# A change to a kernel

A Trainium2 kernel in raw Bass. Each change is traced through the code before it is run; then its result is given, and at the end why.

## The inputs

The reference program's inputs, by name, type and shape:

~~~text
x: float32 [8, 256, 256]
ctx_1024: float32 [8, 77, 256]
fside_BxS2_0: float32 [8, 77]
mask_BxS2_bk0: bool [8, 77]
g_xattn: float32 [4]
g_ffn: float32 [4]
L0_xattn_Wq: float32 [256, 256]
L0_xattn_bq: float32 [256]
L0_xattn_Wk: float32 [256, 256]
L0_xattn_bk: float32 [256]
L0_xattn_Wv: float32 [256, 256]
L0_xattn_bv: float32 [256]
L0_ffn_gate_w: float32 [8, 256]
L0_ffn_gate_bias: float32 [8]
L0_ffn_w1: float32 [8, 256, 256]
L0_ffn_w3: float32 [8, 256, 256]
L0_ffn_w2: float32 [8, 256, 256]
L0_ffn_sw1: float32 [512, 256]
L0_ffn_sw3: float32 [512, 256]
L0_ffn_sw2: float32 [256, 512]
L1_xattn_Wq: float32 [256, 256]
L1_xattn_Wk: float32 [256, 256]
L1_xattn_Wv: float32 [256, 256]
L1_xattn_Wo: float32 [256, 256]
L1_ffn_centroids: float32 [8, 256]
L1_ffn_ln_g: float32 [8, 256]
L1_ffn_ln_b: float32 [8, 256]
L1_ffn_w1: float32 [8, 256, 1024]
L1_ffn_b1: float32 [8, 1024]
L1_ffn_w2: float32 [8, 1024, 256]
L1_ffn_b2: float32 [8, 256]
L2_xattn_ln_x_g: float32 [256]
L2_xattn_ln_x_b: float32 [256]
L2_xattn_ln_l_g: float32 [256]
L2_xattn_ln_l_b: float32 [256]
L2_xattn_q_gamma: float32 [64]
L2_xattn_k_gamma: float32 [64]
L2_xattn_W_q: float32 [256, 256]
L2_xattn_W_kv: float32 [256, 512]
L2_xattn_W_out: float32 [256, 256]
L2_xattn_b_out: float32 [256]
L2_ffn_Ws1: float32 [256, 128]
L2_ffn_Ws2: float32 [128, 256]
L2_ffn_W1: float32 [8, 256, 128]
L2_ffn_W2: float32 [8, 128, 256]
L2_ffn_Wr: float32 [256, 8]
L3_xattn_Wq: float32 [256, 256]
L3_xattn_bq: float32 [256]
L3_xattn_Wkv: float32 [256, 512]
L3_xattn_bkv: float32 [512]
L3_xattn_Wp: float32 [256, 256]
L3_xattn_bp: float32 [256]
L3_ffn_Wg: float32 [256, 8]
L3_ffn_bg: float32 [8]
L3_ffn_We: float32 [8, 256, 256]
L3_ffn_be: float32 [8, 256]
~~~

## The kernel

This version passes the check below. Parts that the changes do not touch are left out, as marked.

~~~python
from contextlib import ExitStack
import concourse.bass as bass
import numpy as np
from concourse import mybir
F32 = mybir.dt.float32
BF16 = mybir.dt.bfloat16
I32 = mybir.dt.int32
U8 = mybir.dt.uint8
ALU = mybir.AluOpType
ACT = mybir.ActivationFunctionType
AX_X = mybir.AxisListType.X
P = 128
BATCH, SEQ, DIM = 8, 256, 256
TOKENS = BATCH * SEQ
TILES = TOKENS // P
TPB = SEQ // P
KD = DIM // P
KEYS = 77
CTX = BATCH * KEYS
EXPERTS = 8
# ... lines 21 to 34 left out
def is_step(i, n):
    return isinstance(i, int) and i == n
# ... lines 37 to 46 left out
def nth(ap, i):
    if isinstance(i, int):
        return ap[:, i, :]
    return ap[:, bass.ds(i, 1), :].rearrange("p a d -> p (a d)")
def span(i, width):
    return slice(i * width, (i + 1) * width) if isinstance(i, int) else bass.ds(i * width, width)
class Chip:
    def __init__(self, nc, ctx):
        self.nc, self.ctx = nc, ctx
        sb = self.sb
        self.x = sb("x_res", [P, TILES, DIM], F32)
        self.xnT = sb("xnT", [P, KD, TOKENS], F32)
        self.ident = sb("ident", [P, P], F32)
# ... lines 60 to 62 left out
        self.bank = ctx.enter_context(nc.psum_tensor("bank", [P, 8, 512], F32))
# ... lines 64 to 73 left out
    def sb(self, name, shape, dt):
        return self.ctx.enter_context(self.nc.sbuf_tensor(name, shape, dt))
class Logits:
    def __init__(self, chip):
        self.chip, self.taken = chip, 0
        self.weights = chip.sb("gate_weights", [P, KD, EXPERTS], F32)
        self.out = chip.bank[:, 0, 0:TILES * EXPERTS]
# ... lines 81 to 87 left out
        for _ in range(n):
# ... lines 89 to 95 left out
class Stage:
    def __init__(self, chip, name, ctx):
        self.chip, self.nc, self.name, self.ctx = chip, chip.nc, name, ctx
    def sb(self, name, shape, dt=F32):
        return self.ctx.enter_context(self.nc.sbuf_tensor(f"{self.name}_{name}", shape, dt))
    def sem(self, name):
        semaphore = self.nc.alloc_semaphore(name=f"{self.name}_{name}")
        self.chip.finished.append(semaphore)
        return semaphore
class LentStage(Stage):
    def __init__(self, chip, name, ctx, areas):
        super().__init__(chip, name, ctx)
        self.areas, self.used = areas, [0] * len(areas)
    def sb(self, name, shape, dt=F32):
# ... lines 110 to 121 left out
    def __init__(self, st, name, depth):
        self.depth = depth
        self.stats = st.sb(f"{name}_stats", [P, depth, 6])
        self.mv = st.sb(f"{name}_mv", [P, depth, 2])
        self.stats_done = st.sem(f"{name}_stats_done")
        self.ready = st.sem(f"{name}_moments_ready")
        self.passed = st.sem(f"{name}_passed")
# ... lines 129 to 134 left out
class Normed:
    def __init__(self, st, name, moments, again=False):
        self.constants, self.moments, self.again = st.chip.powers, moments, again
        self.shifted = st.sb(f"{name}_shifted", [P, moments.depth])
        self.rstd = st.sb(f"{name}_rstd", [P, moments.depth])
        self.widened = st.sem(f"{name}_widened")
        self.shifted_done = st.sem(f"{name}_shifted_done")
        self.rstd_ready = st.sem(f"{name}_rstd_ready")
        self.normed = st.sem(f"{name}_normed")
    def power(self, pool, t, u, n=1):
        at = slice(u, u + n)
# ... lines 146 to 160 left out
class NextNorm:
    def __init__(self, st, banks, keep=None, keep_again=None, affine=None, share=None, depth=2):
        self.chip, self.banks, self.depth = st.chip, banks, depth
        self.keep, self.keep_again, self.affine, self.share = keep, keep_again, affine, share
# ... lines 165 to 177 left out
        before = t - self.depth + 1
# ... lines 179 to 208 left out
        bank = self.banks[u % len(self.banks)]
# ... lines 210 to 218 left out
class AllTiles:
    def __init__(self, norm):
        self.norm, self.per = norm, norm.depth // 2
        self.groups = TILES // self.per
    def group(self, g):
        return [(t, t % self.norm.depth) for t in range(self.per * g, self.per * g + self.per)]
    def vector(self, dve, before=lambda g: None):
# ... lines 226 to 241 left out
class Loads:
    def __init__(self, chip, name):
        self.chip, self.at, self.copies = chip, 0, []
        self.loaded = chip.nc.alloc_semaphore(name=f"{name}_loaded")
# ... lines 246 to 259 left out
    def sync(self, sp):
        for room, dram in self.copies:
            sp.dma_start(room, dram).then_inc(self.loaded, 16)
# ... lines 263 to 273 left out
class Clearing:
    def __init__(self, st, scratch, strips, part=0, parts=1):
        slots = scratch.rows.rearrange("(p r) d -> p (r d)", p=P)
        size = slots.shape[1] // parts
        self.slots = slots[:, part * size:(part + 1) * size]
        self.strips, self.width = strips, size // strips
        self.zeros = st.sb("empty_rows", [P, self.width])
        self.zeros_ready, self.cleared = st.sem("zeros_ready"), st.sem("cleared")
    def vector(self, dve):
        dve.memset(self.zeros[:, :], 0.0).then_inc(self.zeros_ready, 1)
    def sync(self, sp, n):
        sp.wait_ge(self.zeros_ready, 1)
        sp.dma_start(self.slots[:, span(n, self.width)], self.zeros[:, :]).then_inc(self.cleared, 16)
# ... lines 287 to 293 left out
        st = Stage(chip, "begin", ctx)
# ... lines 295 to 304 left out
        block = ctx.enter_context(nc.Block())
        x_rows = a["x"].rearrange("(t p) d -> p t d", p=P)
        @block.sync
        def _(sp):
            for u in range(TILES // per):
                sp.dma_start(chip.x[:, u * per:(u + 1) * per, :],
                             x_rows[:, u * per:(u + 1) * per, :]).then_inc(x_loaded[u], 16)
            sp.dma_start(chip.ident[:, :], a["ident"]).then_inc(small_loaded, 16)
            for n, g in enumerate((a["g_xattn"], a["g_ffn"])):
                sp.dma_start(raw_gate[:, 4 * n:4 * n + 4], g.partition_broadcast(P)).then_inc(small_loaded, 16)
            sp.dma_start(chip.ctxT[:, :, :], load_rows(a["ctxT"])).then_inc(context_loaded, 16)
            ahead.sync(sp)
        @block.vector
        def _(dve):
            for n, value in enumerate((-0.5, LN_EPS, 1 + LN_EPS, LN_EPS ** 2)):
                dve.memset(chip.powers[:, n:n + 1], value).then_inc(powers_ready, 1)
            def arrived(g):
                dve.wait_ge(x_loaded[g], 16)
                dve.sem_inc(norm.x_updated, per)
            tiles.vector(dve, arrived)
            ahead.vector_values(dve)
        @block.gpsimd
        def _(pool):
            pool.wait_ge(powers_ready, 4)
            pool.wait_ge(small_loaded, 48)
            tiles.gpsimd(pool)
        @block.tensor
        def _(pe):
            pe.wait_ge(small_loaded, 48)
            tiles.tensor(pe, halves[0])
            pe.wait_ge(context_loaded, 16)
            ahead.tensor_keys(pe)
            tiles.tensor(pe, halves[1])
            ahead.tensor_values(pe)
        @block.scalar
        def _(act):
            act.wait_ge(small_loaded, 48)
            act.activation(chip.gate[:, :], raw_gate[:, :], ACT.Tanh).then_inc(gate_ready, 1)
            tiles.scalar(act, halves[0])
            ahead.scalar_keys(act)
            tiles.scalar(act, halves[1])
class ContextOfOneHead(Loads):
    HALF = CTX // 2
    def __init__(self, chip, a, ctx):
# ... lines 349 to 354 left out
        st = Stage(chip, "l0kv", ctx)
# ... lines 356 to 388 left out
def single_head_attention(chip, given, feed):
    nc = chip.nc
    with ExitStack() as ctx:
        st = Stage(chip, "l0x", ctx)
        bank = chip.bank
# ... lines 394 to 404 left out
        total = st.sb("total", [P, TPB])
        scale = st.sb("scale", [P, TPB])
        loaded, loads = given.loaded, given.start()
# ... lines 408 to 417 left out
        block = ctx.enter_context(nc.Block())
        @block.sync
        def _(sp):
            def chunk(i, u):
                feed.sync(sp, i, u)
                clearing.sync(sp, 2 * i + u)
            pairs(sp, feed.chunks, chunk)
            clearing.finish(sp)
# ... lines 426 to 544 left out
        def _(pool):
            def batch(b, ahead):
                for u in range(TPB):
                    norm.gpsimd(pool, TPB * b + u, u)
                for u in range(2):
                    feed.low(pool, b, u)
            batches(pool, batch)
HEADS, HEAD = 16, 16
# ... lines 553 to 556 left out
class HeadsAhead(Loads):
    HALF = CTX // 2
    def __init__(self, chip, a, layer):
# ... lines 560 to 581 left out
        sem = self.sem
# ... lines 583 to 585 left out
        self.bias_ready = sem("bias_ready")
    def sem(self, name):
        semaphore = self.chip.nc.alloc_semaphore(name=f"heads{self.layer}_{name}")
        self.sems.append(semaphore)
        return semaphore
# ... lines 591 to 611 left out
        self.bias_parts = [st.sb(f"bias_{n}", [P, CTX], BF16) for n in ("high", "mid")]
    def vector_bias(self, dve):
        bias, rows = self.bias, self.bias_rows
        high, mid = self.bias_parts
# ... lines 616 to 658 left out
def multi_head_attention(chip, given, layer, gate, norm_args, feed, clear=None, areas=()):
    nc = chip.nc
    key_bias = given.key_bias
    with ExitStack() as ctx:
        st = LentStage(chip, f"l{layer}x", ctx, areas)
        bank = chip.bank
# ... lines 665 to 673 left out
        v_parts = [st.sb(f"v_{n}", [KEYS, BATCH, HEADS * (HEAD + 1)], BF16) for n in ("high", "low")]
        v_now = [st.sb(f"v_{n}_now", [KEYS, HEADS * (HEAD + 1)], BF16) for n in ("high", "low")]
# ... lines 676 to 680 left out
        probsT = [st.sb(f"probsT_{n}", [KEYS, HEADS * P], BF16) for n in ("high", "low")]
# ... lines 682 to 715 left out
        width = GROUP * KEYS
        block = ctx.enter_context(nc.Block())
        @block.sync
        def _(sp):
            if clearing is not None:
                for n in range(clearing.strips):
                    clearing.sync(sp, n)
            feed.sync_all(sp)
            if clearing is not None:
                clearing.finish(sp)
# ... lines 726 to 890 left out
        def _(dve):
# ... lines 892 to 901 left out
            def copy_v(batches_of):
                for b in batches_of:
                    dve.wait_ge(v_projected, b + 1)
                    source = (o_bank if b % 2 == 0 else y_bank)[0:KEYS, 0:DIM].rearrange("p (h d) -> p h d", h=HEADS)
# ... lines 906 to 1013 left out
def latent_loads(chip, a):
    loads = Loads(chip, "l2x")
    pre = "L2_xattn_"
    loads.context = loads.place(a["context"].rearrange("(b k) d -> k b d", b=BATCH), BATCH, DIM, parts=KEYS)
    loads.context_g, loads.context_b = loads.place(a[pre + "ln_x_g"], KD), loads.place(a[pre + "ln_x_b"], KD)
    loads.b_out = loads.place(a[pre + "b_out"].partition_broadcast(P), DIM)
    loads.w_kv, loads.w_q, loads.w_out = (loads.weights(a[pre + n]) for n in ("W_kv", "W_q", "W_out"))
    loads.gammas = loads.place(None, 2)
# ... lines 1022 to 1027 left out
def latent_attention(chip, given):
    nc = chip.nc
    gate, both = 2, 2 * DIM
    with ExitStack() as ctx:
        st = Stage(chip, "l2x", ctx)
        bank = chip.bank
# ... lines 1034 to 1063 left out
        total = st.sb("total", [P, TPB * L2_HEADS])
        inverse = st.sb("inverse", [P, TPB * L2_HEADS])
        mixedT = st.sb("mixedT", [P, KD, SEQ])
        sem = st.sem
        loaded, loads, consts_ready = given.loaded, given.start(), sem("consts_ready")
# ... lines 1069 to 1090 left out
        block = ctx.enter_context(nc.Block())
# ... lines 1092 to 1390 left out
        def _(dve):
# ... lines 1392 to 1460 left out
            def invert_sums(b, i):
                dve.wait_ge(probs_ready, SH * b + 2 * i + 2)
                wait(dve, probs_normed, SH * b - SH + 2 * i + 2)
                dve.reciprocal(inverse[:, 2 * i:2 * i + 2], total[:, 2 * i:2 * i + 2]).then_inc(sums_inverted, 1)
            def update_x(t, u):
                dve.wait_ge(out_ready, t + 1)
                dve.wait_ge(x_biased, t + 1)
                dve.scalar_tensor_tensor(out=nth(chip.x, t), in0=y_bank[:, 0:DIM], scalar=chip.gate[:, gate:gate + 1],
                                         in1=nth(chip.x, t), op0=ALU.mult, op1=ALU.add).then_inc(norm.x_updated, 1)
# ... lines 1470 to 1522 left out
        def _(pool):
            def root(sums, ready, count, done):
                pool.wait_ge(ready, count)
                pool.tensor_tensor(sums[:, 2, :], sums[:, 1, :],
                                   chip.powers[0:sums.shape[0], 0:1].to_broadcast([sums.shape[0], sums.shape[2]]),
# ... lines 1528 to 1537 left out
            def place_context(b):
                wait(pool, scores_ready, SH * b - SH)
                k_now = slot_of(kT, b)
                for k in range(KD):
                    pool.tensor_copy(k_now[:, k * L2_KEYS:k * L2_KEYS + KEYS],
                                     c_kT[:, k, span(b, KEYS)]).then_inc(c_kT_placed, 1)
# ... lines 1544 to 1549 left out
            pool.wait_ge(loaded, 16 * loads)
# ... lines 1551 to 1560 left out
            def batch(b, ahead):
                normalise(b, 3)
                for u in range(TPB):
                    t = TPB * b + u
                    pool.tensor_tensor(nth(chip.x, t), nth(chip.x, t), b_out[:, :],
# ... lines 1566 to 1578 left out
                if not is_step(b, 0):
# ... lines 1580 to 1584 left out
class Chain:
    def __init__(self, eng, sem):
        self.eng, self.sem, self.count = eng, sem, 0
    def __call__(self, instruction):
        self.count += 1
# ... lines 1590 to 1597 stand in the diff
        self.high_ready = st.sem(f"{name}high_ready")
        self.low_ready = st.sem(f"{name}low_ready")
    def sync(self, sp, i, u):
        c = 2 * i + u
# ... lines 1602 to 1607 stand in the diff
        act.wait_ge(self.loaded[u], 16 * i + 16)
        act.activation(self.high_part[:, span(c, self.chunk)], self.staging[:, u, :],
                       ACT.Copy).then_inc(self.high_ready, 1)
    def low(self, eng, i, u):
        c = 2 * i + u
        eng.wait_ge(self.high_ready, c + 1)
        eng.tensor_tensor(self.low_part[:, span(c, self.chunk)], self.staging[:, u, :],
                          self.high_part[:, span(c, self.chunk)], ALU.subtract).then_inc(self.low_ready, 1)
# ... lines 1616 to 1624 left out
def pick_largest(dve, chain, values, order, picked, work, column):
    chain(dve.tensor_reduce(column[:, :], values[:, :, :], AX_X, ALU.max))
    chain(dve.tensor_tensor(work[:, :, :], values[:, :, :], wide(column), ALU.is_equal))
    chain(dve.tensor_tensor(work[:, :, :], work[:, :, :], tall(order), ALU.mult))
    chain(dve.tensor_reduce(column[:, :], work[:, :, :], AX_X, ALU.min))
    chain(dve.tensor_tensor(picked[:, :, :], tall(order), wide(column), ALU.is_equal))
HIDE = 1e30
def relu_square_experts(chip, a, ahead):
    nc = chip.nc
    gate = 4 + 2
    with ExitStack() as ctx:
        st = Stage(chip, "l2f", ctx)
        bank = chip.bank
        norm = NextNorm(st, [bank[:, n, :] for n in (6, 7)], depth=8)
        sb, sem = st.sb, st.sem
        ws1, ws2 = sb("Ws1", [P, KD, P]), sb("Ws2", [P, DIM])
        order, ones = sb("order", [P, EXPERTS]), sb("ones", [P, P])
# ... lines 1642 to 1645 left out
        blocks, width = 4, 512
# ... lines 1647 to 1650 left out
        loaded, logits_ready, routed, chained = sem("loaded"), sem("logits_ready"), sem("routed"), sem("chained")
# ... lines 1652 to 1656 left out
        y_ready, added = sem("y_ready"), sem("added")
# ... lines 1658 to 1664 left out
        with nc.Block() as block:
            @block.sync
            def _(sp):
                sp.dma_start(order[:, :], a["order"].partition_broadcast(P)).then_inc(loaded, 16)
                sp.dma_start(ws1[:, :, :], load_rows(a["L2_ffn_Ws1"])).then_inc(loaded, 16)
                sp.dma_start(ws2[:, :], a["L2_ffn_Ws2"]).then_inc(loaded, 16)
                sp.wait_ge(logits_ready, 1)
                ahead.sync(sp)
                def body():
                    def expert(e):
                        wait(sp, added, TILES * e)
# ... lines 1676 to 1681 left out
            def _(pe):
# ... lines 1683 to 1692 left out
                def body():
                    def expert(e):
                        pe.wait_ge(w_loaded, 32 * e + 32)
                        for n in range(blocks):
# ... lines 1697 to 1702 left out
                            for j in range(per):
                                wait(pe, added, TILES * e + n * per + j)
# ... lines 1705 to 1748 left out
            def _(pool):
                for n in range(blocks):
                    pool.wait_ge(relu_ready, n + 1)
                    pool.tensor_tensor(s_h[:, n, :], s_r[:, n, :], s_r[:, n, :], ALU.mult).then_inc(squared, 1)
                tiles.gpsimd(pool)
            @block.vector
            def _(dve):
                chain = Chain(dve, chained)
                chain(dve.memset(ones[:, :], 1.0))
                dve.wait_ge(loaded, 48)
                dve.wait_ge(logits_ready, 1)
                chain(dve.tensor_copy(logits[:, :, :], bank[:, 0, 0:TILES * EXPERTS].rearrange(
                    "p (t e) -> p t e", t=TILES)))
                pick_largest(dve, chain, logits, order, first, work, column)
# ... lines 1763 to 1766 left out
                chain(dve.tensor_tensor(second[:, :], second[:, :], top[:, :], ALU.subtract))
# ... lines 1768 to 1777 left out
                def body():
                    def expert(e):
                        for n in range(blocks):
# ... lines 1781 to 1783 left out
                            for j in range(per):
                                t = n * per + j
                                dve.wait_ge(y_ready, TILES * e + t + 1)
                                share = prob[:, t, e:e + 1] if isinstance(e, int) else prob[:, t, bass.ds(e, 1)]
                                dve.scalar_tensor_tensor(out=chip.x[:, t, :], in0=bank[:, 1, 0:DIM], scalar=share,
                                                         in1=chip.x[:, t, :], op0=ALU.mult,
                                                         op1=ALU.add).then_inc(added, 1)
                    steps(dve, EXPERTS, expert)
                if_routed(dve, body)
                def add(n):
                    for j in range(per):
                        t = per * n + j
                        dve.wait_ge(out_ready, t + 1)
                        dve.scalar_tensor_tensor(out=nth(chip.x, t), in0=out_bank[j % 2], scalar=chip.gate[:, gate:gate + 1],
                                                 in1=nth(chip.x, t), op0=ALU.mult, op1=ALU.add).then_inc(norm.x_updated, 1)
# ... lines 1799 to 1804 left out
                            norm.vector_apply(dve, t, u)
                    if 2 <= g < blocks:
                        ahead.vector_values(dve, range(2 * g - 4, 2 * g - 2))
def nth_row(dram, i):
# ... lines 1809 to 1815 stand in the diff
        st = Stage(chip, "l3f", ctx)
# ... lines 1817 to 1831 stand in the diff
        bias_ready, experts_ready, added, x_done = sem("bias_ready"), sem("experts_ready"), sem("added"), sem("x_done")
        passed, stored = sem("passed"), sem("stored")
        halves = EXPERTS // 2
# ... lines 1835 to 1843 stand in the diff
                sp.dma_start(rows[:, t:t + 2, :], chip.x[:, t:t + 2, :]).then_inc(stored, 16)
            sp.wait_ge(stored, 16 * TILES // 2)
# ... lines 1846 to 1855 stand in the diff
                        wait(pe, added, EXPERTS * t - EXPERTS + 2 * j + 2)
                        n = 0
                        for left, right in ((x_high, high), (x_low, high), (x_high, low)):
                            for k in range(KD):
                                n += 1
                                at = k * EXPERTS * DIM + 2 * j * DIM
                                last = pe.matmul(bank[:, j, :], left[:, k, span(t, P)], right[:, at:at + 2 * DIM],
# ... lines 1863 to 1909 stand in the diff
            chain(dve.tensor_tensor(gates[:, :, :], gates[:, :, :], wide(column), ALU.mult))
            pick_largest(dve, chain, gates, order, first, work, column)
            chain(dve.scalar_tensor_tensor(out=rest[:, :, :], in0=first[:, :, :], scalar=-HIDE, in1=gates[:, :, :],
                                           op0=ALU.mult, op1=ALU.add))
            pick_largest(dve, chain, rest, order, second, work, column)
            chain(dve.tensor_tensor(first[:, :, :], first[:, :, :], second[:, :, :], ALU.add))
            chain(dve.tensor_tensor(gates[:, :, :], gates[:, :, :], first[:, :, :], ALU.mult))
            chain(dve.tensor_reduce(column[:, :], gates[:, :, :], AX_X, ALU.add))
            chain(dve.reciprocal(column[:, :], column[:, :]))
            chain(dve.tensor_scalar(column[:, :], column[:, :], chip.gate[:, gate:gate + 1], None, ALU.mult))
            chain(dve.tensor_tensor(gates[:, :, :], gates[:, :, :], wide(column), ALU.mult))
            dve.sem_inc(gates_ready, 1)
            def step(i):
                for u in range(2):
                    t = 2 * i + u
                    dve.wait_ge(share_ready, t + 1)
                    for e in range(EXPERTS):
                        j = e // 2
# ... lines 1928 to 1947 stand in the diff
        self.rows = nc.dram_tensor(f"{name}_rows", [slots, DIM], F32, kind="Internal").ap()
        self.results = nc.dram_tensor(f"{name}_results", [slots, DIM], F32, kind="Internal").ap()
def slot_tiles(picks):
    return picks * TILES + EXPERTS - 1
class Sorting:
    def __init__(self, st, picks):
        self.picks, self.tiles = picks, slot_tiles(picks)
        sb, sem = st.sb, st.sem
# ... lines 1956 to 1959 left out
        self.earlier, self.ones = sb("earlier", [P, P], BF16), sb("ones", [P, P], BF16)
        self.starts = sb("starts", [P, TILES])
        self.before = sb("before", [P, EXPERTS, EXPERTS])
# ... lines 1963 to 1974 left out
        self.loaded, self.chosen_ready, self.ranked = sem("sort_loaded"), sem("chosen_ready"), sem("ranked")
        self.slots_ready = sem("slots_ready")
        self.loads = 4
    def sync(self, sp, a):
        sp.dma_start(self.tri[:, :], a["tri"]).then_inc(self.loaded, 16)
        sp.dma_start(self.starts[:, :], a["starts"].partition_broadcast(P)).then_inc(self.loaded, 16)
        sp.dma_start(self.before[:, :, :].rearrange("p a b -> p (a b)"),
                     a["before"].partition_broadcast(P)).then_inc(self.loaded, 16)
        sp.dma_start(self.numbers[:, :], a["numbers"][0:self.tiles].partition_broadcast(P)).then_inc(self.loaded, 16)
# ... lines 1984 to 1986 left out
        width = TILES * EXPERTS
# ... lines 1988 to 1996 left out
    def vector_slots(self, dve, chain, masks, rank_bank, count_bank):
        chain(dve.memset(self.ones[:, :], 1.0))
        dve.wait_ge(self.loaded, 16 * self.loads)
# ... lines 2000 to 2033 left out
def scatter_rows(pool, slot, t, source, scratch, scattered):
    pool.indirect_dma_start(out=scratch.rows, out_offset=bass.IndirectOffsetOnAxis(ap=slot[:, t:t + 1], axis=0),
                            in_=source[:, t, :], in_offset=None).then_inc(scattered, 16)
# ... lines 2037 to 2043 left out
class SharedExperts:
# ... lines 2045 to 2047 left out
    def __init__(self, st, weights, half_gate):
        self.chip, self.weights, self.half_gate = st.chip, weights, half_gate
        self.bank = st.chip.bank
        width, chunks = self.WIDTH, self.CHUNKS
        self.x_high, self.x_low = (st.sb(n, [P, 2, KD, width], BF16) for n in ("x_high", "x_low"))
        self.hidden_high, self.hidden_low = (st.sb(n, [P, 2, chunks, width], BF16) for n in ("s_high", "s_low"))
        self.squash, self.hidden = (st.sb(n, [P, 2, width]) for n in ("s_squash", "s_hidden"))
        self.x_high_ready, self.x_low_ready, self.h_ready, self.squashed = (st.sem(n) for n in (
# ... lines 2056 to 2060 left out
        width = self.WIDTH
# ... lines 2062 to 2086 left out
    def high_x(self, act, n, s):
        wait(act, self.h_ready, self.CHUNKS * (n - 1))
        act.activation(self.x_high[:, s, :, :], self.chip.xnT[:, :, span(n, self.WIDTH)],
                       ACT.Copy).then_inc(self.x_high_ready, 1)
# ... lines 2091 to 2105 left out
    def vector(self, dve, n, s):
        def low(c):
# ... lines 2108 to 2132 left out
def silu_experts(chip, a, weights, ahead):
    nc = chip.nc
    gate = 4 + 0
    with ExitStack() as ctx:
        st = Stage(chip, "l0f", ctx)
        bank = chip.bank
        sb, sem = st.sb, st.sem
# ... lines 2140 to 2142 left out
        width = split.shape[3]
        sort = Sorting(st, 2)
        clearing = Clearing(st, scratch, 4, 1, 2)
        bg, order = sb("gate_bias", [P, EXPERTS]), sb("order", [P, EXPERTS])
# ... lines 2147 to 2150 left out
        loaded, logits_ready, chained = sem("loaded"), sem("logits_ready"), sem("chained")
# ... lines 2152 to 2157 left out
            def _(sp):
                sp.dma_start(bg[:, :], a["L0_ffn_gate_bias"].partition_broadcast(P)).then_inc(loaded, 16)
                sp.dma_start(order[:, :], a["order"].partition_broadcast(P)).then_inc(loaded, 16)
                sort.sync(sp, a)
                for n in range(clearing.strips):
                    clearing.sync(sp, n)
                clearing.finish(sp)
# ... lines 2165 to 2177 left out
            def _(act):
                shared.high_x(act, 0, 0)
                shared.high_x(act, 1, 1)
                act.wait_ge(exp_wanted, 1)
                act.activation(scores[:, :, :], scores[:, :, :], ACT.Exp).then_inc(exp_ready, 1)
                shared.scalar(act, 0, 0)
                def step(n, s):
                    shared.high_x(act, n + 1, 1 - s)
                    shared.scalar(act, n, s)
                shared.pairs(act, turns, step)
# ... lines 2188 to 2224 left out
            def _(pool):
                pool.wait_ge(sort.slots_ready, 1)
                pool.wait_ge(clearing.cleared, 16 * clearing.strips)
                for k in range(2):
                    for t in range(TILES):
                        scatter_rows(pool, sort.slot[k], t, chip.keep, scratch, scattered)
                pool.wait_ge(scattered, 16 * 2 * TILES)
# ... lines 2232 to 2244 left out
            def _(sp):
                lanes.sync(sp, placed, h_ready)
# ... lines 2247 to 2275 left out
            def _(act):
                def step(i, q):
                    j, u = lanes.AHEAD * i + q, q % 2
                    act.wait_ge(h_ready, j + 1)
                    wait(act, hidden_ready, j - lanes.AHEAD + 1)
                    act.activation(squash[:, q, :], bank[:, u, 0:DIM], ACT.Tanh, scale=0.5).then_inc(squashed, 1)
                lanes.scalar_loop(act, step, bank, h_ready)
# ... lines 2283 to 2295 left out
            def _(pool):
                def step(i, q):
                    j = lanes.AHEAD * i + q
                    wait(pool, lanes.y_ready, j - lanes.AHEAD + 1)
                    wait_apart(pool, hidden_ready, j + 1, hidden_passed)
                    pool.tensor_copy(hidden_high[:, q, :], hidden[:, q, :]).then_inc(high_ready, 1)
                    pool.wait_ge(high_ready, j + 1)
                    pool.tensor_tensor(hidden_low[:, q, :], hidden[:, q, :], hidden_high[:, q, :],
                                       ALU.subtract).then_inc(low_ready, 1)
                lanes.gpsimd_loop(pool, step)
        combine(chip, "l0c", ahead, sort, scratch, weight, {}, shared, range(BLOCKS_EARLY, blocks))
class PlacedWeights:
    def __init__(self, st, split, width, slots, room=None):
        self.split, self.width, self.slots = split, width, slots
        self.room = room or st.sb("placed", [P, slots, 2, width], BF16)
        self.parts = [self.room[:, :, n, :] for n in range(2)]
        self.copied = [st.sem(f"placed{q}") for q in range(slots)]
# ... lines 2313 to 2321 left out
class TileConstants:
    def __init__(self, st, columns, rows):
        self.columns, self.rows = columns, rows
        self.columns_now = st.sb("columns_now", [P, SlotLanes.AHEAD, columns.shape[2]])
        self.row_now = st.sb("row_now", [P, SlotLanes.AHEAD, DIM])
        self.loaded = [st.sem(f"constants_loaded{q}") for q in range(SlotLanes.AHEAD)]
# ... lines 2328 to 2336 left out
class SlotLanes:
    AHEAD = 4
    def __init__(self, st, scratch, turn_bank, n, expert_of, room=None, constants=None, behind=1):
        self.chip, self.scratch, self.turn_bank, self.n, self.behind = st.chip, scratch, turn_bank, n, behind
        self.groups = -(-n // self.AHEAD)
        self.expert_of, self.constants = expert_of, constants
        sb, sem = st.sb, st.sem
# ... lines 2344 to 2346 left out
        self.high, self.low = (sb(nm, [P, 2, KD, P], BF16) for nm in ("xT_high", "xT_low"))
# ... lines 2348 to 2362 left out
        at = self.expert_of[0:1, j:j + 1] if isinstance(j, int) else self.expert_of[0:1, bass.ds(j, 1)]
        return eng.value_load(at, min_val=0, max_val=EXPERTS - 1)
    def experts(self, engine, j, n):
        at = self.expert_of[0:1, j:j + n] if isinstance(j, int) else self.expert_of[0:1, bass.ds(j, n)]
        _, values = self.chip.nc.values_load_multi_w_load_instructions(
            at, engines=[engine], min_val=0, max_val=EXPERTS - 1,
            skip_runtime_bounds_check_because="the sort counts up to EXPERTS - 1 at most")
# ... lines 2370 to 2497 left out
def combine(chip, name, ahead, sort, scratch, weight, norm_args, shared=None, left=(), areas=()):
    with ExitStack() as inner:
        st = LentStage(chip, name, inner, areas)
# ... lines 2501 to 2512 left out
        block = inner.enter_context(chip.nc.Block())
        @block.sync
        def _(sp):
            if not heads:
                sp.wait_ge(gathered[groups - 1], 16 * per * sort.picks)
            ahead.sync(sp)
# ... lines 2519 to 2588 left out
def relu_experts(chip, a, weights, split_before, ahead):
    nc = chip.nc
    gate = 4 + 1
    with ExitStack() as ctx:
        st = Stage(chip, "l1f", ctx)
        bank = chip.bank
        sb, sem = st.sb, st.sem
# ... lines 2596 to 2600 left out
        order = sb("order", [P, EXPERTS])
# ... lines 2602 to 2605 left out
        high, low = (weights[:, n, :] for n in range(2))
        split = weights[:, :, :].rearrange("p w (e n) -> p w e n", e=EXPERTS)
        loaded, logits_ready, chained = sem("loaded"), sem("logits_ready"), sem("chained")
# ... lines 2609 to 2611 left out
        chunk, slots, in_room = 1024, 8, 4
# ... lines 2613 to 2622 left out
        def high_part(act, c):
            act.wait_ge(w_loaded[c % slots], 16 * (c // slots) + 16)
            act.activation(high[:, span(first + c, chunk)], staging[c % slots], ACT.Copy).then_inc(high_ready, 1)
        def low_part(dve, c):
# ... lines 2627 to 2629 left out
        with nc.Block() as block:
# ... lines 2631 to 2646 left out
            def _(pe):
                chip.logits.rest(pe, logits_ready)
                pe.wait_ge(loaded, 16)
                sort.tensor(pe, bank[:, 1, :], bank[:, 2, :])
            @block.scalar
            def _(act):
                act.wait_ge(tanh_wanted, 1)
                act.activation(weight[:, :], weight[:, :], ACT.Tanh, scale=0.5).then_inc(tanh_ready, 1)
                for c in range(pieces):
                    high_part(act, c)
            @block.vector
            def _(dve):
                chain = Chain(dve, chained)
                dve.wait_ge(loaded, 16)
                dve.wait_ge(logits_ready, 1)
# ... lines 2662 to 2673 left out
            def _(pool):
                pool.wait_ge(sort.slots_ready, 1)
                for t in range(TILES):
                    scatter_rows(pool, sort.slot[0], t, chip.keep, scratch, scattered)
                pool.wait_ge(scattered, 16 * TILES)
        with ExitStack() as inner:
# ... lines 2680 to 2695 left out
            def _(sp):
                lanes.sync(sp, placed, h_ready)
            @block.gpsimd
            def _(pool):
                lanes.gpsimd_loop(pool, lambda i, q: None)
# ... lines 2701 to 2730 left out
            def _(act):
                def step(i, q):
                    j, u = lanes.AHEAD * i + q, q % 2
                    act.wait_ge(biased, j + 1)
                    wait(act, lanes.y_ready, j - 1)
                    act.activation(hidden_high[:, u, :], hidden[u], ACT.Relu).then_inc(high_ready, 1)
                lanes.scalar_loop(act, step, bank, h_ready)
            @block.vector
            def _(dve):
                def step(i, q):
# ... lines 2741 to 2749 left out
                    dve.scalar_tensor_tensor(out=hidden_low[:, u, :], in0=hidden[u], scalar=0.0, in1=hidden_high[:, u, :],
                                             op0=ALU.max, op1=ALU.subtract).then_inc(low_ready, 1)
# ... lines 2752 to 2754 left out
def layer0(chip, a, given, ahead):
    with ExitStack() as ctx:
        st = Stage(chip, "l0", ctx)
        width = a["L0_ffn_weights"].shape[1]
        weights = st.sb("weights", [P, 2, width], BF16)
        with ExitStack() as inner:
            feed = Feed(Stage(chip, "l0w", inner), a["L0_ffn_weights"], weights[:, 0, :], weights[:, 1, :],
                        width // TILES)
            single_head_attention(chip, given, feed)
        silu_experts(chip, a, weights, ahead)
def layer1(chip, a, given, ahead):
    with ExitStack() as ctx:
        st = Stage(chip, "l1", ctx)
        width = a["L1_ffn_weights"].shape[1]
        weights = st.sb("weights", [P, 2, width], BF16)
        part = 3 * width // EXPERTS
        with ExitStack() as inner:
            lent = [weights[:, n, part:].bitcast(F32) for n in range(2)]
            staging = 2 * part // TILES
            feed = Feed(LentStage(chip, "l1w", inner, [lent[0][:, 0:staging]]), a["L1_ffn_weights"][:, 0:part], weights[:, 0, 0:part],
                        weights[:, 1, 0:part], part // TILES)
            multi_head_attention(chip, given, 1, 1, lambda st: {"keep_again": chip.keep, "share": chip.gate[:, 5:6]},
                                 feed, chip.scratch[1], [lent[0][:, staging:], lent[1]])
# ... lines 2778 to 2780 left out
    latent_attention(chip, given)
    chip.release()
    relu_square_experts(chip, a, ahead)
def layer3(chip, a, given, ahead):
    with ExitStack() as ctx:
# ... lines 2786 to 2795 stand in the diff
        return ContextOfOneHead(chip, a, ctx)
    if layer == 2:
        return latent_loads(chip, a)
    if layer < len(LAYERS):
        return HeadsAhead(chip, a, layer)
# ... lines 2801 to 2803 left out
        chip = Chip(nc, ctx)
        chip.out = out
        chip.scratch = [Scratch(nc, "l0", slot_tiles(2) * P), Scratch(nc, "l1", slot_tiles(1) * P)]
# ... lines 2807 to 2815 left out
def lay_out(inputs):
# ... lines 2817 to 2821 left out
    a["ident"] = np.eye(P, dtype=np.float32)
# ... lines 2823 to 2844 left out
    a["order"] = np.arange(EXPERTS, dtype=np.float32) - EXPERTS
# ... lines 2846 to 2849 left out
    for n in ("Wg", "bg", "be"):
        a[f"L3_ffn_{n}"] = inputs[f"L3_ffn_{n}"]
    a["L3_ffn_We"] = inputs["L3_ffn_We"].reshape(EXPERTS, DIM, KD, P).transpose(3, 2, 0, 1).reshape(P, -1)
# ... lines 2853 to 2886 left out
~~~

## The check

Each version is built for the chip and then run in the instruction-level simulator with its race detector on. The run must end, and the outputs must be finite and agree with the reference within bounds. A version can fail by a data race, a semaphore race, a deadlock, NaN or inf, wrong values, a read of memory that it has not written, or a refusal by the build. The simulator fills memory that was never written with NaN and refuses most reads of bytes that still belong to an earlier tile.

## Change 1, to the kernel above

~~~diff
--- before.py
+++ after.py
@@ -1590,8 +1590,8 @@
         instruction.then_inc(self.sem, 1)
         self.eng.wait_ge(self.sem, self.count)
 class Feed:
-    def __init__(self, st, dram, high, low, chunk, name=""):
-        self.dram, self.high_part, self.low_part, self.chunk = dram, high, low, chunk
+    def __init__(self, st, dram, high, low, chunk, name="", smalls=None):
+        self.dram, self.high_part, self.low_part, self.chunk, self.smalls = dram, high, low, chunk, smalls
         self.chunks = dram.shape[1] // chunk
         self.staging = st.sb(f"{name}staging", [P, 2, chunk])
         self.loaded = [st.sem(f"{name}weights_loaded{u}") for u in range(2)]
@@ -1602,6 +1602,8 @@
         wait(sp, self.low_ready, c - 1)
         sp.dma_start(self.staging[:, u, :], self.dram[:, span(c, self.chunk)]).then_inc(self.loaded[u], 16)
     def sync_all(self, sp):
+        if self.smalls is not None:
+            self.smalls.sync(sp)
         pairs(sp, self.chunks, lambda i, u: self.sync(sp, i, u))
     def high(self, act, i, u):
         c = 2 * i + u
@@ -1809,7 +1811,19 @@
     if isinstance(i, int):
         return dram[i]
     return dram[bass.ds(i, 1), :, :].rearrange("a p m -> p (a m)")
-def linear_experts(chip, a, high, low, out):
+STACK = 72
+class LastSmalls:
+    def __init__(self, st, a):
+        self.a = a
+        self.bg, self.order = st.sb("bg", [P, EXPERTS]), st.sb("order", [P, EXPERTS])
+        self.be = st.sb("be", [STACK, DIM])
+        self.loaded = st.sem("loaded")
+    def sync(self, sp):
+        sp.dma_start(self.bg[:, :], self.a["L3_ffn_bg"].partition_broadcast(P)).then_inc(self.loaded, 16)
+        sp.dma_start(self.order[:, :], self.a["order"].partition_broadcast(P)).then_inc(self.loaded, 16)
+        for r in range(0, STACK, 32):
+            sp.dma_start(self.be[r:r + EXPERTS, :], self.a["L3_ffn_be"]).then_inc(self.loaded, 16)
+def linear_experts(chip, a, high, low, smalls, out):
     nc = chip.nc
     gate = 4 + 3
     with ExitStack() as ctx:
@@ -1817,15 +1831,21 @@
         bank = chip.bank
         sb, sem = st.sb, st.sem
         x_high, x_low = (sb(n, [P, KD, TOKENS], BF16) for n in ("x_high", "x_low"))
-        bg, be = sb("bg", [P, EXPERTS]), sb("be", [EXPERTS, DIM])
-        order = sb("order", [P, EXPERTS])
+        bg, be, order = smalls.bg, smalls.be, smalls.order
+        be_stack, be_high = (sb(n, [STACK, DIM], BF16) for n in ("be_stack", "be_high"))
         gates, rest, work = (sb(n, [P, TILES, EXPERTS]) for n in ("gates", "rest", "work"))
         first, second = (sb(n, [P, TILES, EXPERTS]) for n in ("first", "second"))
+        gates_high = sb("gates_high", [P, TILES, EXPERTS], BF16)
+        stacks = sb("stacks", [P, TILES, STACK])
         column = sb("column", [P, TILES])
-        share = sb("share", [P, 2, EXPERTS])
-        shareT = sb("shareT", [EXPERTS, P])
+        share, stack = sb("share", [P, 2, EXPERTS]), sb("stack", [P, 2, STACK])
+        shareT = sb("shareT", [STACK, P], BF16)
         total = sb("total", [P, 2, DIM])
-        loaded, logits_ready, chained = sem("loaded"), sem("logits_ready"), sem("chained")
+        loaded, loads, logits_ready, chained = smalls.loaded, 5, sem("logits_ready"), sem("chained")
+        be_zeroed, be_cast, be_ready = sem("be_zeroed"), sem("be_cast"), sem("be_ready")
+        gates_high_ready, stacks_filled, gates_low_ready = (sem(n) for n in (
+            "gates_high_ready", "stacks_filled", "gates_low_ready"))
+        stack_ready = sem("stack_ready")
         exp_wanted, exp_ready, gates_ready = sem("exp_wanted"), sem("exp_ready"), sem("gates_ready")
         x_high_ready, x_split = sem("x_high_ready"), sem("x_split")
         share_ready, share_transposed, shareT_ready = sem("share_ready"), sem("share_transposed"), sem("shareT_ready")
@@ -1835,9 +1855,6 @@
         block = ctx.enter_context(nc.Block())
         @block.sync
         def _(sp):
-            sp.dma_start(bg[:, :], a["L3_ffn_bg"].partition_broadcast(P)).then_inc(loaded, 16)
-            sp.dma_start(be[:, :], a["L3_ffn_be"]).then_inc(loaded, 16)
-            sp.dma_start(order[:, :], a["order"].partition_broadcast(P)).then_inc(loaded, 16)
             rows = out.rearrange("(t p) d -> p t d", p=P)
             for t in range(0, TILES, 2):
                 sp.wait_ge(x_done, t + 2)
@@ -1846,10 +1863,9 @@
         @block.tensor
         def _(pe):
             chip.logits.rest(pe, logits_ready)
-            pe.wait_ge(loaded, 48)
-            pe.wait_ge(x_split, KD)
             pe.wait_ge(chained, 1)
             def step(i):
+                pe.wait_ge(x_split, i + 1)
                 for u in range(2):
                     t = 2 * i + u
                     for j in range(halves):
@@ -1863,47 +1879,69 @@
                                                  start=(n == 1), stop=(n == 3 * KD))
                         last.then_inc(experts_ready, 1)
                         if j == 2:
-                            pe.wait_ge(share_ready, t + 1)
+                            pe.wait_ge(stack_ready, t + 1)
                             wait(pe, shareT_ready, t)
-                            pe.transpose(bank[0:EXPERTS, 4, 0:P], share[:, u, :], chip.ident[:, :]).then_inc(share_transposed, 1)
+                            pe.transpose(bank[0:STACK, 4, 0:P], stack[:, u, :], chip.ident[:, :]).then_inc(share_transposed, 1)
                     pe.wait_ge(shareT_ready, t + 1)
+                    if is_step(t, 0):
+                        pe.wait_ge(be_ready, 2)
                     wait(pe, x_done, t)
-                    pe.matmul(bank[:, 5, 0:DIM], shareT[:, :], be[:, :], start=True, stop=True).then_inc(bias_ready, 1)
+                    pe.matmul(bank[:, 5, 0:DIM], shareT[:, :], be_stack[:, :], start=True, stop=True).then_inc(bias_ready, 1)
             steps(pe, TILES // 2, step)
         @block.scalar
         def _(act):
-            for k in range(KD):
-                act.activation(x_high[:, k, :], chip.xnT[:, k, :], ACT.Copy).then_inc(x_high_ready, 1)
+            def high_pair(i):
+                act.activation(x_high[:, :, span(i, 2 * P)], chip.xnT[:, :, span(i, 2 * P)], ACT.Copy).then_inc(x_high_ready, 1)
+            high_pair(0)
+            high_pair(1)
             act.wait_ge(exp_wanted, 1)
             act.activation(gates[:, :, :], gates[:, :, :], ACT.Exp).then_inc(exp_ready, 1)
+            act.wait_ge(loaded, 16 * loads)
+            act.wait_ge(be_zeroed, 1)
+            for r in (0, 32):
+                act.activation(be_stack[r:r + EXPERTS, :], be[r:r + EXPERTS, :], ACT.Copy).then_inc(be_ready if r else be_cast, 1)
+            act.activation(be_high[64:64 + EXPERTS, :], be[64:64 + EXPERTS, :], ACT.Copy).then_inc(be_cast, 1)
+            for i in range(2, TILES // 2):
+                high_pair(i)
             def copy_share(t, u):
                 wait(act, added, EXPERTS * (t - 1))
+                act.activation(share[:, u, :], nth(gates, t), ACT.Copy).then_inc(share_ready, 1)
+            def copy_stack(t, u):
                 wait(act, share_transposed, t - 1)
-                act.activation(share[:, u, :], nth(gates, t), ACT.Copy).then_inc(share_ready, 1)
+                act.activation(stack[:, u, :], nth(stacks, t), ACT.Copy).then_inc(stack_ready, 1)
             act.wait_ge(gates_ready, 1)
             copy_share(0, 0)
+            act.activation(gates_high[:, :, :], gates[:, :, :], ACT.Copy).then_inc(gates_high_ready, 1)
+            act.wait_ge(gates_high_ready, 1)
+            act.wait_ge(be_zeroed, 2)
+            for r in (0, 64):
+                act.activation(stacks[:, :, r:r + EXPERTS], gates_high[:, :, :], ACT.Copy).then_inc(stacks_filled, 1)
+            act.wait_ge(gates_low_ready, 1)
+            act.wait_ge(stacks_filled, 2)
+            copy_stack(0, 0)
             def step(i):
                 for u in range(2):
                     t = 2 * i + u
                     if not (u == 1 and is_step(i, TILES // 2 - 1)):
                         copy_share(t + 1, 1 - u)
+                        copy_stack(t + 1, 1 - u)
                     act.wait_ge(share_transposed, t + 1)
                     wait(act, bias_ready, t)
-                    act.activation(shareT[:, :], bank[0:EXPERTS, 4, 0:P], ACT.Copy).then_inc(shareT_ready, 1)
+                    act.activation(shareT[:, :], bank[0:STACK, 4, 0:P], ACT.Copy).then_inc(shareT_ready, 1)
             steps(act, TILES // 2, step)
         @block.vector
         def _(dve):
             chain = Chain(dve, chained)
-            dve.wait_ge(loaded, 48)
+            dve.wait_ge(x_high_ready, 1)
+            dve.tensor_tensor(x_low[:, :, 0:2 * P], chip.xnT[:, :, 0:2 * P], x_high[:, :, 0:2 * P],
+                              ALU.subtract).then_inc(x_split, 1)
+            dve.wait_ge(loaded, 16 * loads)
             dve.wait_ge(logits_ready, 1)
             chain(dve.tensor_tensor(gates[:, :, :], bank[:, 0, 0:TILES * EXPERTS].rearrange(
                 "p (t e) -> p t e", t=TILES), tall(bg), ALU.add))
             chain(dve.tensor_reduce(column[:, :], gates[:, :, :], AX_X, ALU.max))
             chain(dve.tensor_tensor(gates[:, :, :], gates[:, :, :], wide(column), ALU.subtract))
             dve.sem_inc(exp_wanted, 1)
-            for k in range(KD):
-                dve.wait_ge(x_high_ready, k + 1)
-                dve.tensor_tensor(x_low[:, k, :], chip.xnT[:, k, :], x_high[:, k, :], ALU.subtract).then_inc(x_split, 1)
             dve.wait_ge(exp_ready, 1)
             chain(dve.tensor_reduce(column[:, :], gates[:, :, :], AX_X, ALU.add))
             chain(dve.reciprocal(column[:, :], column[:, :]))
@@ -1928,20 +1966,39 @@
                         if e % 2 == 0:
                             dve.wait_ge(experts_ready, halves * t + j + 1)
                         source = bank[:, j, (e % 2) * DIM:(e % 2 + 1) * DIM]
-                        if e == 0:
+                        if e == 1:
                             wait(dve, x_done, t - 1)
-                            dve.tensor_scalar(total[:, u, :], source, share[:, u, 0:1], None,
+                            dve.tensor_scalar(total[:, u, :], source, share[:, u, 1:2], None,
                                               ALU.mult).then_inc(added, 1)
                         else:
-                            dve.wait_ge(added, EXPERTS * t + e)
-                            dve.scalar_tensor_tensor(out=total[:, u, :], in0=source, scalar=share[:, u, e:e + 1],
-                                                     in1=total[:, u, :], op0=ALU.mult, op1=ALU.add).then_inc(added, 1)
+                            sums = nth(chip.x, t) if e % 2 == 0 else total[:, u, :]
+                            if e > 1:
+                                dve.wait_ge(added, EXPERTS * t + e - 1)
+                            dve.scalar_tensor_tensor(out=sums, in0=source, scalar=share[:, u, e:e + 1],
+                                                     in1=sums, op0=ALU.mult, op1=ALU.add).then_inc(added, 1)
                     dve.wait_ge(added, EXPERTS * t + EXPERTS)
-                    dve.tensor_tensor(nth(chip.x, t), nth(chip.x, t), total[:, u, :], ALU.add).then_inc(passed, 1)
+                    dve.wait_ge(bias_ready, t + 1)
+                    dve.tensor_tensor(total[:, u, :], bank[:, 5, 0:DIM], total[:, u, :], ALU.add).then_inc(passed, 1)
                     dve.wait_ge(passed, t + 1)
-                    dve.wait_ge(bias_ready, t + 1)
-                    dve.tensor_tensor(nth(chip.x, t), bank[:, 5, 0:DIM], nth(chip.x, t), ALU.add).then_inc(x_done, 1)
+                    dve.tensor_tensor(nth(chip.x, t), nth(chip.x, t), total[:, u, :], ALU.add).then_inc(x_done, 1)
             steps(dve, TILES // 2, step)
+        @block.gpsimd
+        def _(pool):
+            pool.memset(be_stack[:, :], 0.0).then_inc(be_zeroed, 1)
+            pool.memset(stacks[:, :, :], 0.0).then_inc(be_zeroed, 1)
+            pool.wait_ge(be_zeroed, 2)
+            pool.wait_ge(be_cast, 2)
+            pool.tensor_tensor(be_stack[64:64 + EXPERTS, :], be[64:64 + EXPERTS, :], be_high[64:64 + EXPERTS, :],
+                               ALU.subtract).then_inc(be_ready, 1)
+            pool.wait_ge(be_ready, 2)
+            pool.wait_ge(gates_high_ready, 1)
+            pool.tensor_tensor(stacks[:, :, 32:32 + EXPERTS], gates[:, :, :], gates_high[:, :, :],
+                               ALU.subtract).then_inc(gates_low_ready, 1)
+            for i in range(1, TILES // 2):
+                pool.wait_ge(x_high_ready, i + 1)
+                at = span(i, 2 * P)
+                pool.tensor_tensor(x_low[:, :, at], chip.xnT[:, :, at], x_high[:, :, at],
+                                   ALU.subtract).then_inc(x_split, 1)
 class Scratch:
     def __init__(self, nc, name, slots):
         self.tiles = slots // P
@@ -2786,10 +2843,11 @@
         st = Stage(chip, "l3", ctx)
         width = a["L3_ffn_We"].shape[1]
         high, low = (st.sb(n, [P, width], BF16) for n in ("We_high", "We_low"))
+        smalls = LastSmalls(st, a)
         with ExitStack() as inner:
-            feed = Feed(Stage(chip, "l3w", inner), a["L3_ffn_We"], high, low, width // TILES)
+            feed = Feed(Stage(chip, "l3w", inner), a["L3_ffn_We"], high, low, width // TILES, smalls=smalls)
             multi_head_attention(chip, given, 3, 3, lambda st: {}, feed)
-        linear_experts(chip, a, high, low, chip.out)
+        linear_experts(chip, a, high, low, smalls, chip.out)
 LAYERS = [layer0, layer1, layer2, layer3]
 def attention_loads(chip, a, layer, ctx):
     if layer == 0:
~~~

### Trace

1. Hunks in diff order.
   - `Feed` gains `smalls`, and `sync_all` calls `self.smalls.sync(sp)` before the chunks.
   - `LastSmalls` holds `bg`, `order`, `be` [72, 256] and `loaded`, with five DMAs.
   - `linear_experts` gains `be_stack`, `be_high`, `gates_high`, `stacks`, `stack`, a bf16 `shareT` [72, 128] and new semaphores.
   - Its sync queue drops three loads.
   - PE waits `x_split` per step, transposes `stack` into bank 4 and multiplies `be_stack` into bank 5.
   - ACT casts per pair of tiles and builds the stacks.
   - DVE splits pair 0 and keeps two running sums, `chip.x` and `total`.
   - A new Pool queue does memsets, two low parts and x_low for pairs 1 to 7.
   - `layer3` builds `smalls` outside the inner stack.

2. Loads. `range(0, STACK, 32)` gives 0, 32, 64, so three `be` DMAs plus bg and order make five, and 5*16 = 80 = `16 * loads`. DVE and ACT both wait for the full 80, so no partial count is trusted. `be` rows 8..31 and 40..63 are never written. Are they read? ACT reads `be[r:r+8]` for 0, 32 and 64, and Pool reads 64:72. None of the holes is touched.

3. Lifetime of `loaded`. It is created by `Stage("l3")` and put on `chip.finished`, then incremented during attention's block and waited on in the next. A release between them would break this. `layer3` shows no `chip.release()` between the two calls, while layer 2 writes one out explicitly. The bodies of `release` and the end of `multi_head_attention` are left out, so this stays an unseen remainder. The buffers live in the layer's ctx, outside `inner`, so the DMA targets outlast the first block.

4. The stacked bias. `stacks` columns are 0:8 high, 32:40 low, 64:72 high; `be_stack` rows are be high, be high, be low. The K=72 product is gh*bh + gl*bh + gh*bl, with zeros elsewhere on both sides. ACT writes rows 0:8 and 32:40 after `be_zeroed` 1. Could the second memset supply that 1? Both memsets are on Pool, whose queue is FIFO, and `be_stack` is first. Pool's row 64 write waits `be_zeroed` 2 and `be_cast` 2 (r=0 and be_high). `be_ready` gets one from ACT (r=32) and one from Pool, and every wait asks for both.

5. Does the PE's `if is_step(t, 0)` guard matter if the first step is not unrolled? `steps` is left out. However Pool waits `be_ready` 2 before its `gates_low_ready` increment, ACT waits that before `copy_stack(0, 0)`, and PE needs the resulting `shareT_ready` 1. The order holds by that chain even without the guard.

6. Stacks on ACT. `gates_high` follows `gates_ready`; ACT waits `gates_high_ready` 1 and `be_zeroed` 2, then fills the two high strips. Pool writes 32:40, which are disjoint bytes. `copy_stack(0,0)` waits `gates_low_ready` 1 and `stacks_filled` 2. Reuse: `copy_stack(t)` overwrites the slot of tile t-2 after `share_transposed` t-1, which counts the transpose of t-2. For t=2 that is 1, and for t=15 it is 14. `copy_share(t)` waits `added` 8(t-1), so tile t-2 has been read.

7. x split. `x_split` is incremented by DVE for pair 0 and by Pool for pairs 1 to 7, and PE waits i+1. Can a Pool increment meet the wait for 1? Pool's first one comes after `gates_high_ready`, which follows ACT's wait on `gates_ready`, which DVE raises after the chain. The chain follows the pair 0 subtract on DVE, and the Trainium skill's TensorE page calls DVE's queue strict FIFO; the chain's own completion is waited for. The DVE increment is thus first on every schedule. Pool raises them in order: i=1 gives 2, i=4 gives 5, i=7 gives 8. Each waits `x_high_ready` i+1, so x_high is covered too.

8. Removed waits on PE: `loaded` 48 covered `be`, now replaced by step 5's chain. `x_split` KD moves into the step. `chained` 1 remains, which protects bank 0's logits read before the matmul writes it.

9. DVE sums. Tile t: e=0 writes x with `added` reaching 8t+1; e=1 starts `total` and gives 8t+2. e=2 waits 8t+1 (e=0 done), e=3 waits 8t+2 (e=1 done), e=7 waits 8t+6 (e=5 done). The dependence distance is two and the count matches it. `total[:, u]` is restarted after `x_done` t-1, so tile t-2's last read is over. The final pair waits `added` 8t+8 and `bias_ready` t+1, then `passed` t+1 before reading `total` again. The sum is x + even experts + (odd experts + bias), the same value as before.

10. Banks. PE's reuse of bank j waits 8t-8+2j+2, meaning experts 2j and 2j+1 of tile t-1; the increments still come in e order, so it holds. Bank 5 is read by the `passed` instruction, and the next bias matmul waits `x_done` t, which is later. Bank 4 is rewritten after `shareT_ready` t. `shareT` is rewritten after `bias_ready` t.

11. Cycle search. Startup: ACT does pairs 0 and 1, DVE subtracts, then reaches `exp_wanted`; ACT then does Exp, be casts and pairs 2 to 7; DVE continues to `gates_ready`; ACT to `gates_high`; Pool to `gates_low`; ACT to stack 0. DVE waits on nothing from Pool before that. Steady state at t=5: ACT's `copy_share(6)` needs `added` 40, tiles 0 to 4, none of which needs shareT of tile 5; PE's transpose of 5 needs `stack_ready` 6, made one trip earlier. At t=15 both copies are skipped. No cycle appears.

12. Legality. The transpose is fp32 [128,72] to [72,128] in fp32 PSUM; the bias matmul is bf16 by bf16. Pool operands are all SBUF. DVE has one PSUM tensor per instruction. Partition starts are 0, 32 and 64 with equal starts for inputs and output. Space grows by about 1.1 KiB through attention and a few KiB afterwards; the total cannot be formed from the printed lines.

13. Weighing. No printed line gives a fault. The riskiest new access is PE's read of x_low under the two-engine `x_split`; the `gates_high_ready` wait on Pool, behind `gates_ready`, closes it. The remaining doubts are the unseen release and unseen space in attention. The forecast is a pass.

Verdict before the run: it passes the check (chance of passing: 83 in 100).

### Result

The version passed the check. It also gave the right result on a Trainium2 chip.

## Why change 1 passed

A near version failed with a data race:

~~~text
RaceCondition: Serialization hazard (Pool instruction with Q7 core 4 writing SBUF partitions 64-79 then Pool instruction with Q7 core 0 writing SBUF partitions 64-79): the earlier instruction is Pool instruction #741 and engine Pool is only synchronized with Pool instructions through #740 when the current instruction issues; two Q7 cores both reading, or both writing, the same 16 SBUF partitions at the same time can corrupt data and hang the Pool engine (seen on trn2 hardware). Make the Pool engine wait for the earlier instruction's completion before it issues the current one.
Earlier instruction:
[cut]
~~~

From that version to this one:

~~~diff
--- before.py
+++ after.py
@@ -1987,7 +1987,9 @@
             pool.memset(be_stack[:, :], 0.0).then_inc(be_zeroed, 1)
             pool.memset(stacks[:, :, :], 0.0).then_inc(be_zeroed, 1)
+            pool.wait_ge(be_zeroed, 2)
             pool.wait_ge(be_cast, 2)
             pool.tensor_tensor(be_stack[64:64 + EXPERTS, :], be[64:64 + EXPERTS, :], be_high[64:64 + EXPERTS, :],
                                ALU.subtract).then_inc(be_ready, 1)
+            pool.wait_ge(be_ready, 2)
             pool.wait_ge(gates_high_ready, 1)
             pool.tensor_tensor(stacks[:, :, 32:32 + EXPERTS], gates[:, :, :], gates_high[:, :, :],
~~~

The easiest break was among the Pool instructions, even where they share no bytes. Pool's Q7 cores are counted from an operand's start partition. `pool.memset(stacks[:, :, :], 0.0)` starts at 0, so core 4 writes partitions 64-79. The subtract into `be_stack[64:64 + EXPERTS, :]` starts at 64, so core 0 serves them. The message states the rule: two cores both reading or both writing the same 16 partitions at once can corrupt data and hang Pool; Pool must first wait for the earlier instruction's completion. The Trainium skill's GPSIMD page adds that consecutive Pool instructions are no barrier between cores.

`pool.wait_ge(be_zeroed, 2)` closes that pair. Without it, `be_cast` 2 proves only the first memset, because ACT waited `be_zeroed` 1 before those casts. That fits the near version: Pool synchronized through #740 (likely the `be_stack` memset), with #741 likely the `stacks` memset; the current instruction is likely the subtract at 64.

`pool.wait_ge(be_ready, 2)` guards the reverse pair: core 0 of that subtract, then core 4 of the `stacks[:, :, 32:32 + EXPERTS]` subtract, which starts at 0. `gates_high_ready` does not imply the `be_stack` subtract has completed. The near version lacks both waits; its message shows the first hazard, and a version missing only the second wait is not run. The chip run also gave the right result.

The trace in hindsight. The forecast was right. The trace noted both decisive waits, in steps 4 and 5, but only as ordering for `be_stack` bytes and for the PE's first bias matmul. Step 12 recorded the Pool operands' starts without asking which Q7 core serves partitions 64-79, and step 13 named the two-engine `x_split` as riskiest, so the hazard the near version met was never tested.

Step 3 rested on the left-out `release` and the end of `multi_head_attention`, and step 12 left open a space total that could not be formed; step 5 noted that `steps` is left out, but its chain of waits does not depend on it. The build and run settle the space doubt, and the pass shows no release fault in the simulator; the chip run gave the right result too.

To carry over. When a Pool queue mixes instructions whose operands start at different partitions, count the Q7 cores from each start and check that a completion wait stands between any two in which different cores touch the same 16 partitions, even when the tensors are different.
